# A change to a kernel

A Trainium2 kernel in raw Bass. Each change is traced through the code before it is run; then its result is given, and at the end why.

## The inputs

From the reference program:

~~~python
kernel_name = 'mk_gnn_preln_d4_gnn_r32_426ea2'
~~~

The reference program's inputs, by name, type and shape:

~~~text
x: float32 [3125, 128]
src: int32 [50000]
dst: int32 [50000]
edge_attr_64: float32 [50000, 64]
L0_gnn_W: float32 [128, 128]
L0_gnn_b: float32 [128]
L0_gnn_gamma: float32 [128]
L0_gnn_beta: float32 [128]
L1_gnn_Wq: float32 [128, 128]
L1_gnn_bq: float32 [128]
L1_gnn_Wk: float32 [128, 128]
L1_gnn_bk: float32 [128]
L1_gnn_Wv: float32 [128, 128]
L1_gnn_bv: float32 [128]
L1_gnn_We: float32 [64, 128]
L1_gnn_Wskip: float32 [128, 128]
L1_gnn_bskip: float32 [128]
L1_gnn_g1: float32 [128]
L1_gnn_b1: float32 [128]
L1_gnn_g2: float32 [128]
L1_gnn_b2: float32 [128]
L1_gnn_Wf1: float32 [128, 512]
L1_gnn_bf1: float32 [512]
L1_gnn_Wf2: float32 [512, 128]
L1_gnn_bf2: float32 [128]
L2_gnn_fc1_w: float32 [384, 128]
L2_gnn_attn_l1: float32 [3, 128]
L2_gnn_attn_r1: float32 [3, 128]
L2_gnn_res1_w: float32 [384, 128]
L2_gnn_bias1: float32 [3, 128]
L2_gnn_fc2_w: float32 [128, 384]
L2_gnn_attn_l2: float32 [1, 128]
L2_gnn_attn_r2: float32 [1, 128]
L2_gnn_res2_w: float32 [128, 384]
L2_gnn_bias2: float32 [1, 128]
L3_gnn_Wl0: float32 [128, 128]
L3_gnn_Wr0: float32 [128, 128]
L3_gnn_b0: float32 [128]
L3_gnn_g0: float32 [128]
L3_gnn_be0: float32 [128]
L3_gnn_rm0: float32 [128]
L3_gnn_rv0: float32 [128]
L3_gnn_Wl1: float32 [128, 128]
L3_gnn_Wr1: float32 [128, 128]
L3_gnn_b1: float32 [128]
L3_gnn_g1: float32 [128]
L3_gnn_be1: float32 [128]
L3_gnn_rm1: float32 [128]
L3_gnn_rv1: float32 [128]
~~~

## The kernel

This version passes the check below. Parts that the changes do not touch are left out, as marked.

~~~python
from contextlib import ExitStack
import concourse.bass as bass
import numpy as np
from concourse import mybir
F32 = mybir.dt.float32
BF16 = mybir.dt.bfloat16
I32 = mybir.dt.int32
ALU = mybir.AluOpType
ACT = mybir.ActivationFunctionType
AX_X = mybir.AxisListType.X
P = 128
N, E, D, ED = 3125, 50000, 128, 64
# ... lines 13 to 18 left out
GC = 4
NG = -(-E // (P * GC))
CH = NG * GC
# ... lines 22 to 24 left out
H1, C1 = 8, 16
# ... lines 26 to 29 left out
BANK = 512
UNROLL = 4
WEIGHTED = {"attn": (H1, C1, 0.25), "gat1": (H2, D, 1.0), "gat2": (1, D, 1.0)}
PASSES = tuple(WEIGHTED)
# ... lines 34 to 50 left out
NPR = NG // 2
PB = 2 * GC
# ... lines 53 to 67 left out
def groups_by(b):
    return max(0, b - SAME0) * NG // (NB - SAME0)
# ... lines 70 to 72 left out
assert NG % 2 == 0 and CH % QA == 0 and CQ <= P
def width(name):
    return WEIGHTED[name][0] * (WEIGHTED[name][1] + 1)
class Count:
    def __init__(self, sem, passes, n):
        self.sem = sem
        self.base = {p: n * i for i, p in enumerate(passes)}
    def at(self, p, i, back=0):
        return self.base[p] + i - back + 1
class RingSignal:
    def __init__(self, sems, passes, dmas=1, n=NG):
# ... lines 84 to 91 left out
    def at(self, p, g, before=0):
        return (g // self.ring + 1 - before) * self.each + self.base[p][g % self.ring]
# ... lines 94 to 99 left out
    def at(self, name, turn=0):
        return self.base + self.index[name] + turn * self.n
def ticks(stages):
    for i in range(-2, NPR + 2):
        for what, per, off in stages:
            n = per * i + off
            if 0 <= n < (NG if per == 2 else NPR):
# ... lines 107 to 109 left out
        self.sem, self.n, self.place, self.seq = sem, 0, {}, {}
# ... lines 111 to 119 left out
    def at(self, stage, name, j=NJ - 1):
        return self.place[stage, name, j]
# ... lines 122 to 125 left out
def gnn_stack_kernel(nc, out, x, src, dst, edge_attr_64, **w):
    ctx = ExitStack()
    with ctx:
        def sb(name, shape, dt=F32):
            return ctx.enter_context(nc.sbuf_tensor(name, shape, dt))
        def sem(name):
            return ctx.enter_context(nc.semaphore(name))
# ... lines 133 to 139 left out
        same_hbm = hbm("same_hbm", [NG, P, GC * P], BF16)
        q_tab = hbm("q_tab", [NP, D])
        row_tab = {"attn": hbm("t_attn", [NP, 2 * D]), "gat1": hbm("t_gat1", [NP, D + H2]),
                   "gat2": hbm("t_gat2", [NP, D + 1])}
        adj_hbm = hbm("adj_hbm", [NC, P, KEYS * P], BF16)
        starts = {"attn": hbm("starts_q", [EP + NP, D]), "gat1": hbm("starts_er1", [EP + NP, H2]),
                  "gat2": hbm("starts_er2", [EP + NP, 2])}
        er_tab = {"gat1": hbm("er_gat1", [NP, H2]), "gat2": hbm("er_gat2", [NP, 2])}
        ends = {p: hbm(f"ends_{p}", [EP + P + CH, width(p)]) for p in PASSES}
        ident = sb("ident", [P, P])
# ... lines 150 to 159 left out
        span_m = sb("span_m", [H1, 4, CH])
        spread = sb("spread", [H1, P])
# ... lines 162 to 207 left out
        rec = sb("rec", [P, 2, NT * H1])
# ... lines 209 to 211 left out
        er_all = {"gat1": sb("er_all1", [P, NT, H2]), "gat2": sb("er_all2", [P, NT, 2])}
# ... lines 213 to 224 left out
        def place(at, parts, *dims):
            n = int(np.prod(dims))
            letters = "abcd"[:len(dims)]
            return arena[0:parts, at:at + n].rearrange(f"p ({' '.join(letters)}) -> p {' '.join(letters)}",
                                                       **dict(zip(letters, dims)))
# ... lines 230 to 238 left out
        brk_b = place(27180, PB * H1, UNROLL, P + 1)
        fwd = place(27696, PB * H1, 2, P)
        mx = place(27952, PB * H1, 2, P)
        edge_m = place(28208, PB * H1, NPR, 2)
# ... lines 243 to 247 left out
        y_attn = place(3400, P, NT, D)
        yt_attn = place(6600, P, NP)
        hid = place(9800, P, FF // P, NP)
        tab_attn = place(22600, P, NT, D + H2)
        tab_gat1 = place(9700, P, NT, D + 1)
        at_gat1 = place(12925, P, H2, NP)
        neg_b = place(22525, P, 2, H2, TURN * P)
        pos_b = place(25597, P, 2, H2, TURN * P)
        first_rows = place(23384, CQ, QA, D)
        er_r = place(23896, CQ, QA, P * H2)
        goes_on = place(25432, CQ, QA, P)
        r_rows = place(9700, CQ, QA, wide_w)
        z_rows = place(11748, CQ, QA, wide_w)
        f_rows = place(13296, CQ, QA, wide_w)
        ex_sb = place(14844, P, 4, CH)
# ... lines 263 to 271 stand in the diff
        adj_v = 2 * KEYS * P // 2
        xs0 = carve(arena, {"xs": (P, (NT, XW), BF16)}, adj_v)["xs"]
        vrow_at = adj_v + NT * XW // 2
        hn = carve(arena, {"hn": (P, (NT, D), F32)}, vrow_at)["hn"]
        work_at = vrow_at + NC * DG * D
        adj = carve(arena, {"adj": (P, (2, KEYS, P), BF16)})["adj"]
        adj_end = adj[:, (NC - 1) % 2, :, :].rearrange("p k s -> p (k s)")[:, 0:KEYS * LAST]
        early_steps = carve(arena, {"es": (P, (NC, P), I32), "ed": (P, (NC, P), I32), "key_i": (P, (NC, P), I32),
                                    "lo_s": (P, (NC, P), F32)}, vrow_at)
        es, ed, key_i, lo_s = (early_steps[k] for k in ("es", "ed", "key_i", "lo_s"))
        look = carve(arena, {"cmp": (P, (NC, CH - 1), F32), "val_i": (P, (CH,), I32), "val_f": (P, (CH,), F32),
                             }, 8000)
        cmp, val_i, val_f = (look[k] for k in ("cmp", "val_i", "val_f"))
        work = carve(arena, {"iota_rep": (P, (P, BATCH), BF16), "lo_t": (P, (NC, P), BF16), "key_t": (P, (NC, P), BF16),
# ... lines 286 to 317 left out
        logit = sb("logit", [P, 2, PB * H1])
        dif = sb("dif", [P, 2, PB * H1])
# ... lines 320 to 326 left out
        ps = ctx.enter_context(nc.psum_tensor("ps", [P, 8 * BANK], F32))
        def bank(b, n=1):
            return ps[:, b * BANK:(b + n) * BANK]
# ... lines 330 to 341 left out
        wp = tuple(WEIGHTED)
        rows_in = RingSignal([sem(f"rows_in{i}") for i in range(RB)], wp, GC)
        starts_in = RingSignal([sem(f"starts_in{i}") for i in range(4)], ("attn",))
        attr_in = RingSignal([sem(f"attr_in{i}") for i in range(4)], ("attn",))
        brk_in = RingSignal([sem(f"brk_in{i}") for i in range(4)], wp, n=NPR)
# ... lines 347 to 350 left out
        same_done = Count(sem("same_done"), ("gcn",), NG)
# ... lines 352 to 371 left out
        attr_t_done = Count(sem("attr_t_done"), ("attn",), NG)
        attr_sb_done = Count(sem("attr_sb_done"), ("attn",), NG)
        e_done = Count(sem("e_done"), ("attn",), NG)
        kve_done = Count(sem("kve_done"), ("attn",), NG)
        prod_done = Count(sem("prod_done"), wp, NG)
        logit_done = Count(sem("logit_done"), wp, NG)
        logit_t_done = Count(sem("logit_t_done"), wp, NPR)
        fwd_done = Count(sem("fwd_done"), wp, NPR)
        max_done = Count(sem("max_done"), wp, NPR)
        max_t_done = Count(sem("max_t_done"), wp, NPR)
        kept_done = Count(sem("kept_done"), wp, NPR)
        dif_done = Count(sem("dif_done"), wp, NPR)
        exp_done = Count(sem("exp_done"), wp, NPR)
        msg_done = Count(sem("msg_done"), wp, NG)
        same_f_done = Count(sem("same_f_done"), wp, NG)
        sum_done = Count(sem("sum_done"), wp, NG)
        evac_done = Count(sem("evac_done"), wp, NG)
        half_sum = Count(sem("half_sum"), ("gat1",), NG)
        half_evac = Count(sem("half_evac"), ("gat1",), NG)
        dst_done = Count(sem("dst_done"), ("attn",), NG)
        edge_m_ps = sem("edge_m_ps")
        span_dve, span_exp, span_set = sem("span_dve"), sem("span_exp"), sem("span_set")
        spread_ps = sem("spread_ps")
        col_ps, col_ex, col_done, col_back, col_out = (sem(f"col_{k}") for k in ("ps", "ex", "done", "back", "out"))
# ... lines 396 to 422 left out
        act_o.lay("gat2", ("sda", 0), ("mid", 1), ("apa", 0), ("hi", 0))
        dve_o.lay("gat2", ("den", 0), ("rec", 0), ("num", 0), ("yr", 0), ("xad", 0), ("bna", 0), ("aga", 0), ("r1", 1),
# ... lines 425 to 439 left out
        for p in ("gcn",) + PASSES + ("sage1", "sage2"):
            if p in WEIGHTED:
# ... lines 442 to 449 left out
        bnd_c, s_bnd = own_chain("s_bnd", ["ps", "sb", "link", "cont"])
        wt_c, s_wts = own_chain("s_wts", ["ps", "sb"])
        bn_c, s_bn = own_chain("s_bn", ["var", "sd", "rs", "a", "b1", "b2", "b3"])
        in_c, s_in = own_chain("s_in", ["ps", "by_dl", "tiny", "read", "cum_ps", "tot", "cum", "max", "scan", "ex", "last"])
# ... lines 454 to 466 left out
        def count(j):
            return TURNS[j][1] - TURNS[j][0]
        def part(ap, t):
            return ap[:, t * P:(t + 1) * P]
        def split_of(j, s):
            return xs0[:, TURNS[j][0]:TURNS[j][1], s * D:(s + 1) * D]
        def split_at(order, b):
            return [(step, j) for step, j in order.seq["n0"]
                    if SPLIT_AT[step] + 3 * j // 2 == b]
        def nodes_of(ap, j):
            return ap[..., TURNS[j][0] * P:TURNS[j][1] * P]
        def units(ch):
            return slice(ch * DG, ch * DG + (DG if ch < NC - 1 else 1))
        def rows_of(ch):
# ... lines 481 to 488 stand in the diff
            heads, cols, _ = WEIGHTED[p]
            return 1 if p == "attn" else heads
        cols_of, at_cols = {}, 0
        for p in PASSES:
            cols_of[p] = at_cols
            at_cols += col_chunks(p) + 1
        def col_at(p, ch):
            return cols_of[p] + ch + 1
        SPAN_STEPS = 5
        span_of, at_span = {}, 0
        for p in PASSES:
            span_of[p] = at_span + SPAN_STEPS
            at_span += SPAN_STEPS + 3 * (col_chunks(p) + 1)
        def span_end(p):
# ... lines 503 to 509 left out
        def _(sp):
# ... lines 511 to 597 left out
            for g in range(NG):
                store_same(g)
                if g + UNROLL < NG:
# ... lines 601 to 603 left out
                elif g in (71, 73):
                    p = ("gat1", "gat2")[(g - 71) // 2]
# ... lines 606 to 634 left out
            def edge_pass(p):
                c = chains["x_" + p]
                W = width(p)
                heads = WEIGHTED[p][0]
# ... lines 639 to 655 left out
                def load_breaks(i):
                    if i >= UNROLL:
                        sp.wait_ge(max_done.sem, max_done.at(p, i, UNROLL))
                    v = breaks[i * PB:(i + 1) * PB, 0:P + 1].rearrange("k (a e) -> k a e", a=1)
                    sp.dma_start(brk_b[0:PB * heads, i % UNROLL, :],
                                 v.to_broadcast([PB, heads, P + 1])).then_inc(brk_in.of(i), 16)
# ... lines 662 to 674 left out
                for g in range(NG):
# ... lines 676 to 678 left out
                for g in (NG - 2, NG - 1):
# ... lines 680 to 682 left out
                load(z_rows[:, :, 0:W], v[:, :, 0, :])
                load(f_rows[:, :, 0:W], v[:, :, P - 1, :])
# ... lines 685 to 687 left out
                load(ends[p][EP + P:EP + P + CH, :].rearrange("(a t) c -> t a c", a=QA), r_rows[:, :, 0:W])
# ... lines 689 to 693 left out
                store_row(node_rows(row_tab["attn"], j), tiles(tab_gcn, j)[:, :, D:3 * D])
            edge_pass("attn")
            for j in range(NJ):
                sp.wait_ge(dve_o.sem, dve_o.at("attn", "el", j))
                store_row(node_rows(row_tab["gat1"], j), tiles(tab_attn, j))
                store_row(node_rows(er_tab["gat1"], j), tiles(er_all["gat1"], j))
            edge_pass("gat1")
            for j in range(NJ):
                sp.wait_ge(feat_out, TURNS[j][1])
                store_row(node_rows(row_tab["gat2"], j), tiles(tab_gat1, j))
                store_row(node_rows(er_tab["gat2"], j), tiles(er_all["gat2"], j))
            edge_pass("gat2")
# ... lines 706 to 724 left out
        def _(pool):
# ... lines 726 to 728 left out
            g.memset(ident[:, :], 0.0)
# ... lines 730 to 746 left out
            g.affine_select(out=ident[:, :], in_=ident[:, :], compare_op=ALU.not_equal, fill=1.0, base=0,
# ... lines 748 to 752 left out
            with pool.If(unsorted_pool > 0):
# ... lines 754 to 769 left out
                with pool.Fori(0, NG) as i:
# ... lines 771 to 792 left out
                pool.wait_ge(s_sort_dma, 16 * (5 + NG * (3 * GC + 1) + 3))
# ... lines 794 to 834 left out
                    pool.wait_ge(dve_o.sem, dve_o.at("attn", "el", j - 2))
                    scatter("gat1", j - 2)
            def edge_pass(p):
# ... lines 838 to 844 left out
                for n in range(NG):
                    if p == "attn" and n >= AHEAD:
                        pool.wait_ge(dst_done.sem, dst_done.at(p, n, AHEAD))
                    elif p != "attn" and n >= BEHIND:
                        pool.wait_ge(sum_done.sem, sum_done.at(p, n, BEHIND))
                    if n >= RB:
                        pool.wait_ge(rows_in.of(n), rows_in.at(p, n, 1))
                        pool.wait_ge(msg_done.sem, msg_done.at(p, n, RB))
# ... lines 853 to 870 left out
                pool.wait_ge(dve_o.sem, dve_o.at("attn", "el", j))
                scatter("gat1", j)
            edge_pass("gat1")
            for j in range(NJ):
                pool.wait_ge(feat_out, TURNS[j][1])
                scatter("gat2", j)
            edge_pass("gat2")
        @block.scalar
        def _(act):
# ... lines 880 to 928 left out
            def keys_copied(c0, c1, lo_bank, key_bank):
                for k, (tile, b) in enumerate(((lo_t, lo_bank), (key_t, key_bank))):
                    act.wait_ge(keys_ps, (1 if c0 == 0 else 3) + k)
                    copy(tile[:, c0:c1, :].rearrange("p c s -> p (c s)"), ps[:, b * BANK:b * BANK + (c1 - c0) * P])\
# ... lines 933 to 976 left out
            def edge_pass(p):
                W = width(p)
                heads, nc_, scale = WEIGHTED[p]
                v_out = ends[p][0:EP, :].rearrange("(g k p) c -> g p k c", k=GC, p=P)
                def store_ends(g):
                    if p == "gat1":
                        act.wait_ge(half_evac.sem, half_evac.at(p, g))
                    act.wait_ge(evac_done.sem, evac_done.at(p, g))
                    act.dma_start(v_out[g], o_b[:, g % 2, 0:GC * W].rearrange("p (k c) -> p k c", k=GC))\
# ... lines 986 to 991 left out
                def keep_max(i):
                    act.wait_ge(max_done.sem, max_done.at(p, i))
                    copy(edge_m[0:PB * heads, i, :], mx[0:PB * heads, i % 2, ::P - 1]).then_inc(kept_done.sem, 1)
                def exps(i):
                    act.wait_ge(dif_done.sem, dif_done.at(p, i))
# ... lines 997 to 999 left out
                    o = msg[:, s0:s0 + 2, 0:GC * W].rearrange("p s (k c) -> p s k c", k=GC)[:, :, :, heads * nc_:W]
                    if p != "attn":
                        a.activation(bank(0)[:, 0:PB * heads], dif[:, i % 2, 0:PB * heads], ACT.Exp, scale=scale)
# ... lines 1003 to 1012 left out
                def evac(g):
                    o = o_b[:, g % 2, 0:GC * W].rearrange("p (k c) -> p k c", k=GC)
                    if g >= 2:
                        act.wait_ge(ends_out.of(g), ends_out.at(p, g, 1))
                    if p == "gat1":
                        act.wait_ge(half_sum.sem, half_sum.at(p, g))
                        copy(o[:, 0:2, :], sum_banks(2 * g)[:, :, 0:W]).then_inc(half_evac.sem, 1)
                        act.wait_ge(sum_done.sem, sum_done.at(p, g))
                        copy(o[:, 2:4, :], sum_banks(2 * g + 1)[:, :, 0:W]).then_inc(evac_done.sem, 1)
                    else:
                        act.wait_ge(sum_done.sem, sum_done.at(p, g))
                        s = bank(4, 2).rearrange("p (b c) -> p b c", c=BANK) if p == "attn" else sum_banks(g)
                        copy(o.rearrange("p (b k) c -> p b k c", b=2),
                             s.rearrange("p b (k c) -> p b k c", k=2)[:, :, :, 0:W]).then_inc(evac_done.sem, 1)
                if p in er_all:
# ... lines 1028 to 1030 left out
                    copy(er_c[:, :, 0:n].rearrange("p t c -> p c t"),
                         ps[:, 0:n * BANK].rearrange("p (c t) -> p c t", c=n)[:, :, 0:CH]).then_inc(s_steps, 1)
# ... lines 1033 to 1039 left out
                a.activation(ex_h[0:heads, :, :], ex_h[0:heads, :, :], ACT.Exp, scale=scale).then_inc(span_exp, 1)
                def out_rows(ch):
                    act.wait_ge(col_back, col_at(p, ch))
                    b = bank(ch % 2)[0:CQ, :]
                    if ch == 0:
                        copy(r_rows[:, :, heads * nc_:W], b[:, 0:QA * heads].rearrange("t (a h) -> t a h", a=QA)).then_inc(col_out, 1)
# ... lines 1046 to 1102 left out
                    act.wait_ge(pe_o.sem, pe_o.at("attn", f"f{o}", j))
# ... lines 1104 to 1115 left out
                act.wait_ge(pe_o.sem, pe_o.at("gat1", "tr", j))
# ... lines 1117 to 1120 left out
                    act.wait_ge(pe_o.sem, pe_o.at("gat1", "lin", j))
                    if j >= 2:
                        act.wait_ge(dve_o.sem, dve_o.at("gat1", "elu", j - 2))
# ... lines 1124 to 1131 left out
                act.wait_ge(act_o.sem, act_o.at("gat1", "neg", j))
# ... lines 1133 to 1135 left out
            edge_pass("gat2")
# ... lines 1137 to 1146 left out
            in_turns(act_o, "gat2", sda=deviation("gat2", 0, "aga"), mid=middle("gat2"),
                     apa=normed("gat2", 0, "nma", x_sb, h_sb, ACT.Relu), hi=high("gat2", act_o, "apa"))
# ... lines 1149 to 1164 left out
        def _(pe):
            mm = nc.tensor.matmul
            c = chains["prep"]
            pe.wait_ge(s_steps, c.at("look_ps"))
            mm(ps[0:1, 0:1], falls[:, :], ones[0:CQ, 0:1], start=True, stop=True).then_inc(s_steps, 1)
            pe.wait_ge(s_steps, c.at("sort_pool"))
            unsorted_pe = pe.value_load(unsorted_i[0:1, 0:1], min_val=0, max_val=EP)
            with pe.If(unsorted_pe > 0):
                for step, mat in (("pre", upper), ("tot", ones)):
                    pe.wait_ge(s_sort, sort_c.at(step))
                    for n0 in range(0, NP, BANK):
                        n1 = min(n0 + BANK, NP)
                        i = mm(ps[:, n0:n1], mat[:, :], held[:, n0:n1], start=True, stop=True)
# ... lines 1178 to 1180 left out
            for a in range(QA):
                mm(ps[:, a * CQ:(a + 1) * CQ], src_rf[:, a, :], ident[0:CQ, 0:CQ], start=True, stop=True)
                i = mm(ps[:, BANK + a * CQ:BANK + (a + 1) * CQ], dst_rf[:, a, :], ident[0:CQ, 0:CQ], start=True, stop=True)
            i.then_inc(s_steps, 1)
            pe.wait_ge(s_steps, c.end)
            mm(ps[:, 2 * BANK:2 * BANK + CH], bc(ident[:, 0:1], [P, P]), dst_f[:, :], start=True, stop=True)\
                .then_inc(last_ps, 1)
            for a in range(QA):
                mm(ps[0:CQ, 6 * BANK + 400 + a:6 * BANK + 401 + a], dst_f[:, a * CQ:(a + 1) * CQ], ident[:, P - 1:P],
                   start=True, stop=True)
            mm(ps[0:H1, 6 * BANK:6 * BANK + CH], bc(ident[:, P - 1:P], [P, H1]), dst_f[:, :], start=True, stop=True)
            mm(ps[0:H1, 7 * BANK + 64:7 * BANK + 64 + CH], bc(ident[:, 0:1], [P, H1]), dst_f[:, :], start=True, stop=True)\
                .then_inc(s_bnd, 1)
            pe.wait_ge(step_cmp, 1)
            for turn in range(HTURNS):
                slot, n = turn % 2, min(WIDE, CH - turn * WIDE)
                pe.wait_ge(s_hot, turn + 1)
                for k in range(n):
                    i = mm(bank(7)[:, 0:NT], hot_lo[:, slot, :, k], hot_hi[:, slot, :, k],
# ... lines 1200 to 1202 left out
            def keys_of(c0, c1, lo_bank, key_bank):
                for tile, b in ((lo_s, lo_bank), (key_i, key_bank)):
                    for ch in range(c0, c1):
                        at = b * BANK + (ch - c0) * P
                        i = nc.tensor.transpose(ps[:, at:at + P], tile[:, ch, :].bitcast(F32) if tile is key_i else tile[:, ch, :],
                                                ident[:, :])
                    i.then_inc(keys_ps, 1)
            keys_of(0, SOON, 0, 1)
            def spmm(ch, dl):
# ... lines 1212 to 1218 left out
                for t in range(NT):
                    lhs = adj[:, ch % 2, t * DG + dl, :] if ch < NC - 1 else adj_end[:, t * P:(t + 1) * P]
                    i = mm(bank(4 + n % 4)[:, 0:3 * D + 1], lhs, xs0[:, t, 0:3 * D + 1], start=t == 0, stop=t == NT - 1)
                i.then_inc(spmm_done, 1)
            pe.wait_ge(keys_t, 2)
            for b in range(NB):
# ... lines 1225 to 1227 left out
                for e in range(BATCH):
                    at = (b % 2 * 2 + e // 4) * BANK + e % 4 * KEYS
                    i = mm(ps[:, at:at + KEYS], hot_e[:, b % 3, :, e], hot_k[:, b % 3, :, e], start=True, stop=True)
# ... lines 1231 to 1238 left out
            def degrees(ch):
                for half in range(2):
                    a0, a1 = max(SPAN[ch][0], half * HALF), min(SPAN[ch][1], (half + 1) * HALF)
                    if a0 < a1:
                        off = SPAN_AT[ch] - SPAN[ch][0]
                        g0 = half * HALF
                        i = mm(bank(2 + half)[0:DG, a0 - g0:a1 - g0], vdeg[:, ch, :], sel_b[:, off + a0:off + a1],
# ... lines 1246 to 1261 left out
            def in_degrees():
                pe.wait_ge(s_in, in_c.at("tiny"))
                for t in range(NT):
                    m = min(P, NGRP * DG - t * P)
                    i = mm(bank(7)[0:m, t:t + 1], by_dl[:, :, :].rearrange("d g e -> d (g e)")[:, t * P:t * P + m],
                           ones[0:DG, 0:1], start=True, stop=True)
                i.then_inc(s_in, 1)
            def in_sums():
                pe.wait_ge(s_in, in_c.at("cum_ps"))
                mm(bank(6)[:, 0:NT], upper[:, :], deg[:, 1, :], start=True, stop=True)
                mm(bank(6)[:, 32:32 + NT], ones[:, :], deg[:, 1, :], start=True, stop=True).then_inc(s_in, 1)
            def pick(i, p):
# ... lines 1274 to 1278 left out
                for half in range(2):
# ... lines 1280 to 1282 left out
                    for dl in range(DG):
# ... lines 1284 to 1293 left out
                        for ch in use:
# ... lines 1295 to 1300 left out
                            for s, l in enumerate(lhs):
                                i_ = mm(bank(half * 4 + dl)[:, a0 - g0:a1 - g0], l, sel_of[p][:, off + a0:off + a1],
# ... lines 1303 to 1306 left out
            def stream(i):
                for n, (ch, t0, t1) in enumerate(PIECE):
                    u = i * NPIECE + n
                    pe.wait_ge(adj_in[u % RING], 16 * (u // RING + 1))
                    if ch == 0:
                        stage = "gat2" if i == 0 else "sage1"
# ... lines 1313 to 1315 left out
                    for t in range(t0, t1):
                        for dl in range(DG if ch < NC - 1 else 1):
                            at = ((t - t0) * DG + dl if ch < NC - 1 else t - t0) * P
                            m = mm(bank(ch % 2 * 4 + dl)[:, 0:3 * D], ring[:, u % RING, at:at + P],
                                   xs1[:, t, :, :].rearrange("p s c -> p (s c)"), start=t == 0, stop=t == NT - 1)
                    m.then_inc(spmm_done, 1)
            def edge_pass(p):
                W = width(p)
                heads, cols, _ = WEIGHTED[p]
                kh = PB * heads
                n_er = starts[p].shape[1]
                if p in er_all:
                    cs = chains["s_" + p]
                    pe.wait_ge(s_steps, cs.at("er_ps"))
                    for a in range(QA):
                        for h in range(n_er):
                            i = nc.tensor.transpose(ps[:, h * BANK + a * CQ:h * BANK + (a + 1) * CQ],
                                                    er_r[:, a, h:P * n_er:n_er], ident[0:CQ, 0:CQ])
                    i.then_inc(s_steps, 1)
                    pe.wait_ge(s_steps, cs.end)
                def attr_t(g):
# ... lines 1337 to 1339 left out
                    for k in range(GC):
                        i = nc.tensor.transpose(bank(0)[0:ED, k * P:(k + 1) * P], at_b[:, g % UNROLL, k, :], ident[:, :])
                    i.then_inc(attr_t_done.sem, 1)
                def edge_terms(g):
# ... lines 1344 to 1346 left out
                    for k in range(GC):
                        i = mm(bank((1, 6)[g % 2])[:, k * D:(k + 1) * D], at_t[:, g % 2, k * P:(k + 1) * P], w_e[:, :],
                               start=True, stop=True)
                    i.then_inc(e_done.sem, 1)
                def dst_rows(g):
# ... lines 1352 to 1354 left out
                    pe.wait_ge(starts_in.of(g), starts_in.at(p, g))
                    for k in range(GC):
                        i = mm(bank((3, 7)[g % 2])[:, k * D:(k + 1) * D], same_f[:, g % RB, k, :],
                               q_b[:, g % UNROLL, k, :], start=True, stop=True)
                    i.then_inc(dst_done.sem, 1)
                def logit_t(i):
                    pe.wait_ge(logit_done.sem, logit_done.at(p, 2 * i + 1))
                    if i >= 1:
                        pe.wait_ge(fwd_done.sem, fwd_done.at(p, i, 1))
                    nc.tensor.transpose(bank(TURN_BANK[p])[0:kh, 0:P], logit[:, i % 2, 0:kh], ident[:, :])\
                        .then_inc(logit_t_done.sem, 1)
                def max_t(i):
                    pe.wait_ge(max_done.sem, max_done.at(p, i))
                    if i >= 1:
# ... lines 1369 to 1386 stand in the diff
                        i = mm(o, same_f[:, g % RB, k, :], msg[:, g % 4, k * W:(k + 1) * W], start=True, stop=True)
                        if p == "gat1" and k == 1:
                            i.then_inc(half_sum.sem, 1)
                    i.then_inc(sum_done.sem, 1)
                if p == "attn":
                    ticks([(logit_t, 1, -1), (sums, 2, -4), (attr_t, 2, 2), (edge_terms, 2, 1), (dst_rows, 2, 1),
# ... lines 1393 to 1408 stand in the diff
                        pe.wait_ge(span_dve, span_end(p))
                        pe.wait_ge(evac_done.sem, evac_done.at(p, NG - 1))
                    else:
                        pe.wait_ge(col_ex, col_at(p, ch - 1) - PASSES.index(p) - 1)
                    for e in range(4):
                        if p == "attn":
                            lhs = spread[:, :]
                        else:
                            lhs = bc(ident[0:heads, ch - 1:ch], [heads, P])
                        i = mm(bank(4 + e)[:, 0:CH], lhs, ex_h[0:heads, e, :], start=True, stop=True)
                    i.then_inc(spread_ps, 1)
                def cols_in(ch):
                    if ch == 0:
                        pe.wait_ge(span_set, PASSES.index(p) + 1)
                        pe.wait_ge(s_steps, chains["x_" + p].at("r_out"))
                    elif ch >= 2:
                        pe.wait_ge(col_done, col_at(p, ch - 1))
                    for s, t in enumerate((z_rows, f_rows)):
                        for a in range(QA):
                            if ch == 0:
                                o, src_v = bank(s)[0:heads, a * CQ:(a + 1) * CQ], t[:, a, heads * cols:W]
                            elif p == "attn":
# ... lines 1431 to 1433 left out
                            i = nc.tensor.transpose(o, src_v, ident[0:CQ, 0:CQ])
                    i.then_inc(col_ps, 1)
                def back(ch):
# ... lines 1437 to 1439 left out
                    for a in range(QA):
                        if ch == 0:
                            i = nc.tensor.transpose(bank(0)[0:CQ, a * heads:(a + 1) * heads],
                                                    t_den[0:heads, a * CQ:(a + 1) * CQ], ident[0:heads, 0:heads])
                        else:
                            i = nc.tensor.transpose(bank(ch % 2)[0:CQ, a * P:(a + 1) * P],
                                                    t_col[:, ch - 1, a * CQ:(a + 1) * CQ], ident[:, :])
# ... lines 1447 to 1455 left out
            def transposed(stage, src, b, after, free):
                def step(j):
                    after(j)
                    free(j)
                    for k, t in enumerate(range(*TURNS[j])):
                        i = nc.tensor.transpose(part(bank(b(j)), k), src[:, t, :], ident[:, :])
# ... lines 1462 to 1475 left out
            def weights_turned():
                pe.wait_ge(s_wt, WTS)
                for i in range(16):
                    mm(bank(4 + i // 4)[:, i % 4 * D:(i % 4 + 1) * D], raw[:, i, :], ident[:, :], start=True, stop=True)
                for h in range(H2):
                    for l in range(2):
                        mm(bank(2)[:, l * H2 + h:l * H2 + h + 1], raw[:, h, :], a1[:, l, h:h + 1], start=True, stop=True)
                    i = mm(bank(3)[:, 2 * h:2 * h + 2], raw[:, 6 + h, :], a2[:, :], start=True, stop=True)
                i.then_inc(s_wts, 1)
            def lin(j):
                of_act("gcn", "scl", 2)(j)
                for k, t in enumerate(range(*TURNS[j])):
                    i = mm(part(bank(j % 2), k), part(agg_t, t), w0[:, :], start=True, stop=True)
# ... lines 1489 to 1491 left out
                elif j == 2:
                    pe.wait_ge(s_wts, wt_c.end)
            def qkv(j):
                of_act("gcn", "hc")(j)
                of_dve("gcn", "skp", 1)(j)
                for k, t in enumerate(range(*TURNS[j])):
                    i = mm(bank(4 + k), part(ht_gcn, t), w_qkvs[:, :], start=True, stop=True)
# ... lines 1499 to 1504 left out
            def ffn1(o):
                def step(j):
                    of_act("attn", "yc")(j)
                    of_act("attn", f"g{o}", 1)(j)
                    mm(bank(1 + o)[:, 0:count(j) * P], w_f1[:, o * P:(o + 1) * P], nodes_of(yt_attn, j), start=True, stop=True)\
                        .then_inc(pe_o.sem, 1)
                return step
            def ffn2(j):
                of_act("attn", "g3")(j)
                of_dve("attn", "z", 1)(j)
                for k, t in enumerate(range(*TURNS[j])):
                    for o in range(4):
                        i = mm(part(bank(5), k), part(hid[:, o, :], t), w_f2[:, o, :], start=o == 0, stop=o == 3)
                i.then_inc(pe_o.sem, 1)
            def elr(j):
                of_act("attn", "hc")(j)
                of_dve("attn", "el", 1)(j)
                for k, t in enumerate(range(*TURNS[j])):
                    i = mm(bank(7)[:, k * 6:(k + 1) * 6], part(h_flat, t), u1[:, :, :].rearrange("p l h -> p (l h)"),
# ... lines 1524 to 1529 left out
            def heads_t(j):
                of_dve("gat1", "num")(j)
                of_act("gat1", "tc", 1)(j)
                for h in range(H2):
                    for k, t in enumerate(range(*TURNS[j])):
                        i = nc.tensor.transpose(part(bank(h), k), agg_of("gat1")[:, t, h * D:(h + 1) * D], ident[:, :])
                i.then_inc(pe_o.sem, 1)
            def heads_lin(j):
                of_act("gat1", "tc")(j)
                of_act("gat1", "pos", 1)(j)
                for h in range(H2):
                    o = bank(3 + h)[:, 0:count(j) * P]
                    mm(o, fc1_t[:, h, :], nodes_of(at_gat1[:, h, :], j), start=True, stop=False)
                    i = mm(o, res1_t[:, h, :], nodes_of(h_flat, j), start=False, stop=True)
                i.then_inc(pe_o.sem, 1)
            def feat(j):
                of_dve("gat1", "elu")(j)
                for k, t in enumerate(range(*TURNS[j])):
                    if t >= 2:
                        pe.wait_ge(feat_out, t - 1)
                    for h in range(H2):
                        i = mm(bank(6 + t % 2)[:, 0:2 * D + 2], part(pos_b[:, j % 2, h, :], k), w2[:, h, :],
# ... lines 1552 to 1554 left out
            edge_pass("gat2")
            for i, p in enumerate(("sage1", "sage2")):
                stream(i)
                pick(1 + i, p)
                def node_lin(name, after, lhs, b, rhs, freed):
                    def step(j):
                        after(j)
                        freed(j)
                        for k, t in enumerate(range(*TURNS[j])):
                            m = mm(part(bank(b), k), lhs(j, k, t), rhs, start=True, stop=True)
# ... lines 1565 to 1572 left out
        def _(dve):
# ... lines 1574 to 1594 left out
            v.tensor_copy(unsorted_i[:, :], ps[0:1, 0:1]).then_inc(s_steps, 1)
            dve.wait_ge(s_steps, c.at("sort_pool"))
            unsorted_dve = dve.value_load(unsorted_i[0:1, 0:1], min_val=0, max_val=EP)
            with dve.If(unsorted_dve > 0):
# ... lines 1599 to 1610 left out
                tt(run[:, :], ps[:, 0:NP], held[:, :], ALU.subtract).then_inc(s_sort_dve, 1)
# ... lines 1612 to 1614 left out
                v.tensor_tensor_scan(held[:, :], bc(ones[:, 0:1], [P, NP]), ps[:, 0:NP], 0.0, ALU.mult, ALU.add)\
                    .then_inc(s_sort_dve, 1)
                dve.wait_ge(s_sort_dve, CH + 3)
                tt(held[:, :], held[:, :], ps[:, 0:NP], ALU.subtract).then_inc(s_sort_dve, 1)
# ... lines 1619 to 1643 left out
            v.tensor_copy(dst_f[:, :], ps[:, BANK:BANK + CH]).then_inc(s_steps, 1)
            v.tensor_copy(src_i[:, :], ps[:, 0:CH])
            v.tensor_copy(dst_i[:, :], ps[:, BANK:BANK + CH]).then_inc(s_small, 1)
# ... lines 1647 to 1650 left out
            v.tensor_copy(val_i[:, :], ps[:, 2 * BANK:2 * BANK + CH]).then_inc(step_cmp, 1)
# ... lines 1652 to 1694 left out
                def at(t):
                    return t[:, c0:c1, :]
# ... lines 1697 to 1722 left out
            v.tensor_copy(dst_fl[:, 0, :], bank(6)[0:H1, 0:CH])
            v.tensor_copy(dst_fl[:, 1, :], bank(7)[0:H1, 64:64 + CH]).then_inc(s_bnd, 1)
# ... lines 1725 to 1755 left out
            def spans(k):
# ... lines 1757 to 1762 left out
                else:
                    dve.wait_ge(s_bnd, bnd_c.end)
                    ts(span_m[:, 2:4, :], span_m[:, 0:2, :], -1.0, BIG, ALU.add, ALU.mult)
                    v.tensor_copy(spread[:, :].rearrange("h (g c) -> h g c", c=C1),
                                  bc(ident[0:H1, 0:H1].rearrange("h (g c) -> h g c", c=1), [H1, H1, C1]))
# ... lines 1768 to 1847 left out
            for half in range(2):
                i = tt(by_dl[:, half * HALF:(half + 1) * HALF, :],
                       bc(bank(2 + half)[0:DG, 0:HALF].rearrange("d (g e) -> d g e", e=1), [DG, HALF, DG]),
                       bc(ident[0:DG, 0:DG].rearrange("d (g e) -> d g e", g=1), [DG, HALF, DG]), ALU.mult)
# ... lines 1852 to 1920 left out
            def edge_pass(p):
                W = width(p)
                heads, nc_, _ = WEIGHTED[p]
                kh = PB * heads
                def terms(g):
# ... lines 1926 to 1945 left out
                    if i >= 2:
                        dve.wait_ge(logit_t_done.sem, logit_t_done.at(p, i, 2))
                        dve.wait_ge(dif_done.sem, dif_done.at(p, i, 2))
# ... lines 1949 to 1956 left out
                def maxima(i):
# ... lines 1958 to 1962 left out
                    b = brk_b[0:kh, i % UNROLL, :]
                    v.tensor_tensor_scan(fwd[0:kh, s, :], b[:, 0:P], bank(TURN_BANK[p])[0:kh, 0:P][:, ::-1], -BIG, ALU.add, ALU.max)\
                        .then_inc(fwd_done.sem, 1)
                    dve.wait_ge(fwd_done.sem, fwd_done.at(p, i))
                    if i >= 2:
                        dve.wait_ge(max_t_done.sem, max_t_done.at(p, i, 2))
                        dve.wait_ge(kept_done.sem, kept_done.at(p, i, 2))
                    v.tensor_tensor_scan(mx[0:kh, s, :], b[:, P:0:-1], fwd[0:kh, s, ::-1], -BIG, ALU.add, ALU.max)\
                        .then_inc(max_done.sem, 1)
                def difs(i):
# ... lines 1973 to 1975 left out
                    tt(dif[:, i % 2, 0:kh], logit[:, i % 2, 0:kh], bank(TURN_BANK[p])[:, 256:256 + kh], ALU.subtract)\
                        .then_inc(dif_done.sem, 1)
                def messages(g):
                    r = g % RB
                    dve.wait_ge(exp_done.sem, exp_done.at(p, g // 2))
                    m = msg[:, g % 4, 0:GC * W].rearrange("p (k c) -> p k c", k=GC)
                    e = m[:, :, heads * nc_:W].rearrange("p k (h c) -> p k h c", c=1)
# ... lines 1983 to 1990 left out
                    tt(m[:, :, 0:heads * nc_].rearrange("p k (h c) -> p k h c", h=heads), rows_v, e, ALU.mult).then_inc(msg_done.sem, 1)
                if p != "attn":
                    cs, n = chains["s_" + p], starts[p].shape[1]
                    dve.wait_ge(s_steps, cs.at("er_scan"))
                    dve.wait_ge(s_firsts, firsts[p])
                    v.tensor_copy(er_r[:, :, (P - 1) * n:P * n], first_rows[:, :, 0:n])
                    ts(goes_on[:, :, :], goes_on[:, :, :], 0.0, None, ALU.is_equal).then_inc(er_flag, 1)
                    dve.wait_ge(er_flag, PASSES.index(p))
                    for a in range(QA):
                        for h in range(n):
                            er_h = er_r[:, a, h:P * n:n][:, ::-1]
                            last = v.tensor_tensor_scan(er_h, goes_on[:, a, :], er_h, 0.0, ALU.mult, ALU.add)
                    last.then_inc(s_steps, 1)
                    dve.wait_ge(s_steps, cs.end)
                ticks([(maxima, 1, -1), (terms, 2, 0), (difs, 1, -1), (terms, 2, 1), (messages, 2, -2), (messages, 2, -1)])
                k0 = span_end(p) - SPAN_STEPS
# ... lines 2007 to 2016 stand in the diff
                tt(ex(0)[:, 0:1], R[:, 0:1], R[:, 0:1], ALU.subtract)
                tt(ex(3)[:, 0:1], R[:, 0:1], R[:, 0:1], ALU.subtract)
                tt(ex(1), last_v, R, ALU.subtract)
                v.tensor_copy(M[:, 0:1], lpen[:, 0:1])
                tt(M[:, 1:CH], R[:, 0:CH - 1], lpen[:, 1:CH], ALU.add).then_inc(span_dve, 1)
                after(2)
                tt(M, M, first_v, ALU.max).then_inc(span_dve, 1)
                after(3)
                tt(ex(2), first_v, M, ALU.subtract)
                tt(ex(3)[:, 1:CH], R[:, 0:CH - 1], M[:, 1:CH], ALU.subtract).then_inc(span_dve, 1)
                after(4)
                ts(ex_h[0:heads, :, :], ex_h[0:heads, :, :], 0.0, None, ALU.min).then_inc(span_set, 1)
                dve.wait_ge(span_exp, PASSES.index(p) + 1)
                tt(ex_h[0:heads, ::3, :], ex_h[0:heads, ::3, :], span_m[0:heads, 0:2, :], ALU.mult).then_inc(span_dve, 1)
                after(5)
                steps = 5
                for ch in range(col_chunks(p) + 1):
                    if ch == 0:
                        e, z, f = ex_h[0:heads, :, :], bank(0)[0:heads, 0:CH], bank(1)[0:heads, 0:CH]
# ... lines 2036 to 2103 left out
            def weighted(p):
                heads, nc_, _ = WEIGHTED[p]
# ... lines 2106 to 2125 left out
                    o = tiles(y_attn, j).rearrange("p k (h c) -> p k h c", h=heads) if p == "attn" else n
# ... lines 2127 to 2130 left out
                dve.wait_ge(pe_o.sem, pe_o.at("attn", "elr", j))
                el_v = bank(7)[:, 0:count(j) * 2 * H2].rearrange("p (k l h) -> p k l h", l=2, h=H2)
                v.tensor_copy(tiles(tab_attn, j)[:, :, D:D + H2], el_v[:, :, 0, :])
                v.tensor_copy(tiles(er_all["gat1"], j), el_v[:, :, 1, :]).then_inc(dve_o.sem, 1)
            def zed(j):
                dve.wait_ge(dve_o.sem, dve_o.at("attn", "bf", j))
# ... lines 2137 to 2152 left out
                dve.wait_ge(act_o.sem, act_o.at("gat1", "ex", j))
# ... lines 2154 to 2156 left out
            def tables(j):
                for t in range(*TURNS[j]):
# ... lines 2159 to 2161 left out
                    v.tensor_copy(er_all["gat2"][:, t, :], f[:, D:D + 2])
                    tt(h_sb[:, t, :], f[:, D + 2:2 * D + 2], rows["L2_gnn_bias2"][:, :], ALU.add).then_inc(feat_out, 1)
            in_turns(dve_o, "gat1", **weighted("gat1"), elu=elu, out=tables)
            edge_pass("gat2")
# ... lines 2166 to 2178 left out
            in_turns(dve_o, "gat2", **weighted("gat2"),
                     yr=by_turn(dve_o, "gat2", "num", lambda j: tiles(agg_of("gat2"), j)[:, :, 0:D],
                                lambda j: tiles(agg_of("gat2"), j)[:, :, 0:D], on(h_sb), ALU.add),
                     xad=by_turn(dve_o, "gat2", "yr", on(x_sb), lambda j: tiles(agg_of("gat2"), j)[:, :, 0:D], on(x_sb), ALU.add),
                     bna=stats("gat2", 0, x_sb, "xad"), aga=joined("gat2", 0, "bna"), rsa=inverse("gat2", 0, "sda"),
                     nma=offset("gat2", 0, "rsa"), r1=split1("gat2", "hi"), r2=split2("gat2"))
# ... lines 2185 to 2238 left out
~~~

## The check

Each version is built for the chip and then run in the instruction-level simulator with its race detector on. The run must end, and the outputs must be finite and agree with the reference within bounds. A version can fail by a data race, a semaphore race, a deadlock, NaN or inf, wrong values, a read of memory that it has not written, or a refusal by the build. The simulator fills memory that was never written with NaN and refuses most reads of bytes that still belong to an earlier tile.

## Change 1, to the kernel above

~~~diff
--- before.py
+++ after.py
@@ -263,9 +263,9 @@
         u_col = place(16412, P, CH)
         s_col = place(16804, P, CH)
         t_col = place(17196, P, H2, CH)
-        ex_h = place(18372, H1, 4, CH)
-        run_m = place(19940, H1, CH)
-        top_m = place(20332, H1, CH)
+        ex_h = place(0, H1, 4, CH)
+        run_m = place(1568, H1, CH)
+        top_m = place(1960, H1, CH)
         u_den = place(20724, H1, CH)
         s_den = place(21116, H1, CH)
         t_den = place(21508, H1, CH)
@@ -481,8 +481,11 @@
             return v_late[:, ch % 2, 0:(DG if ch < NC - 1 else 1), :]
         SUM_BANKS = (4, 6, 1)
         TURN_BANK = {"attn": 2, "gat1": 3, "gat2": 3}
+        def sum_bank(i):
+            return SUM_BANKS[i % 3 if i < 2 * NG - 2 else i - (2 * NG - 2)]
         def sum_banks(i):
-            return bank(SUM_BANKS[i % 3], 2).rearrange("p (b c) -> p b c", c=BANK)
+            return bank(sum_bank(i), 2).rearrange("p (b c) -> p b c", c=BANK)
+        EDGE_BANKS = {"attn": (0, 1), "gat1": (2, 3), "gat2": (2, 3)}
         def agg_of(p):
             return agg[:, 0:NT * width(p)].rearrange("p (t c) -> p t c", t=NT)
         def col_chunks(p):
@@ -1369,18 +1372,34 @@
                         pe.wait_ge(dif_done.sem, dif_done.at(p, i, 1))
                     nc.tensor.transpose(bank(TURN_BANK[p])[:, 256:256 + kh], mx[0:kh, i % 2, :], ident[0:kh, 0:kh])\
                         .then_inc(max_t_done.sem, 1)
+                def block_maxima():
+                    pe.wait_ge(kept_done.sem, kept_done.at(p, NPR - 1))
+                    if p != "attn":
+                        pe.wait_ge(dif_done.sem, dif_done.at(p, NPR - 1))
+                        pe.wait_ge(evac_done.sem, evac_done.at(p, NG - 3))
+                    for s in range(2):
+                        for k in range(PB):
+                            i = mm(bank(EDGE_BANKS[p][s])[0:heads, k:CH:PB], ident[0:kh, k * heads:(k + 1) * heads],
+                                   edge_m[0:kh, :, s], start=True, stop=True)
+                    i.then_inc(edge_m_ps, 1)
                 def sums(g):
+                    if g == NG - 2:
+                        block_maxima()
                     pe.wait_ge(msg_done.sem, msg_done.at(p, g))
                     if p != "attn":
                         pe.wait_ge(same_f_done.sem, same_f_done.at(p, g))
                     free = {"attn": 1, "gat1": 2, "gat2": 3}[p]
                     if g >= free:
                         pe.wait_ge(evac_done.sem, evac_done.at(p, g, free))
+                    if p == "gat1" and g == NG - 1:
+                        pe.wait_ge(half_evac.sem, half_evac.at(p, g, 1))
                     for k in range(GC):
                         if p == "gat1":
-                            if k == 2 and g >= 1:
+                            if k == 2 and g == NG - 1:
+                                pe.wait_ge(evac_done.sem, evac_done.at(p, g, 1))
+                            elif k == 2 and g >= 1:
                                 pe.wait_ge(half_evac.sem, half_evac.at(p, g, 1))
-                            o = bank(SUM_BANKS[(2 * g + k // 2) % 3] + k % 2)[:, 0:W]
+                            o = bank(sum_bank(2 * g + k // 2) + k % 2)[:, 0:W]
                         else:
                             b = 4 + k // 2 if p == "attn" else SUM_BANKS[g % 3] + k // 2
                             o = bank(b)[:, (k % 2) * 256:(k % 2) * 256 + W]
@@ -1393,16 +1412,8 @@
                            (max_t, 1, -1), (sums, 2, -3), (attr_t, 2, 3), (edge_terms, 2, 2), (dst_rows, 2, 2)])
                 else:
                     ticks([(logit_t, 1, -1), (sums, 2, -4), (max_t, 1, -1), (sums, 2, -3)])
-                pe.wait_ge(kept_done.sem, kept_done.at(p, NPR - 1))
                 if p == "gat1":
                     pe.wait_ge(half_evac.sem, half_evac.at(p, NG - 1))
-                elif p == "gat2":
-                    pe.wait_ge(evac_done.sem, evac_done.at(p, NG - 1))
-                for s in range(2):
-                    for k in range(PB):
-                        i = mm(bank(s)[0:heads, k:CH:PB], ident[0:kh, k * heads:(k + 1) * heads], edge_m[0:kh, :, s],
-                               start=True, stop=True)
-                i.then_inc(edge_m_ps, 1)
                 def spread_of(ch):
                     if ch == 1:
                         pe.wait_ge(span_exp, PASSES.index(p) + 1)
@@ -2007,10 +2018,11 @@
                 def after(n):
                     dve.wait_ge(span_dve, k0 + n)
                 cont, link, cpen, lpen = (span_m[0:heads, k, :] for k in range(4))
-                last_v, first_v = bank(0)[0:heads, 0:CH], bank(1)[0:heads, 0:CH]
+                last_v, first_v = (bank(b)[0:heads, 0:CH] for b in EDGE_BANKS[p])
                 R, M = run_m[0:heads, :], top_m[0:heads, :]
                 ex = lambda k: ex_h[0:heads, k, :]
                 dve.wait_ge(edge_m_ps, PASSES.index(p) + 1)
+                dve.wait_ge(msg_done.sem, msg_done.at(p, NG - 1))
                 v.tensor_tensor_scan(R, cpen, last_v, -BIG, ALU.add, ALU.max).then_inc(span_dve, 1)
                 after(1)
                 tt(ex(0)[:, 1:CH], R[:, 0:CH - 1], R[:, 1:CH], ALU.subtract)
~~~

### Trace

1. The hunks in order.
 - `ex_h`, `run_m` and `top_m` move from arena columns 18372, 19940 and 20332 to 0, 1568 and 1960. All three lie on partitions 0 to 7.
 - New `sum_bank(i)` feeds `sum_banks`, and new `EDGE_BANKS` names PSUM banks (0,1) for attn and (2,3) for gat1 and gat2.
 - PE: the block-maxima matmuls move into `block_maxima()`, called from `sums` at g = NG-2. New waits appear for g = NG-1 in gat1.
 - PE: the old block after the ticks goes, with its `kept_done` wait and gat2's `evac_done(NG-1)` wait. gat1's `half_evac` wait stays.
 - DVE: `last_v` and `first_v` come from `EDGE_BANKS`, and a `msg_done` wait for NG-1 is added.

2. Constants. NG = ceil(50000/512) = 98, CH = 392, NPR = 49, PB = 8. The strided output `k:CH:PB` gives 49 columns, matching the 49 columns of `edge_m[0:kh, :, s]`. For k = 0..7 it fills all 392 columns of one bank, under 512. The `start=True` matmuls into one bank clear bits only, not data, as the Trainium skill's PSUM page says, and nothing accumulates there, so the interleaving keeps its values.

3. When does `block_maxima` run? Tick i runs `logit_t(i-1)`, `sums(2i-4)`, `max_t(i-1)`, `sums(2i-3)`, with i from -2 to 50. `sums(96)` falls at i = 50 and `max_t(48)` at i = 49, so every turn transpose is already issued. In attn, `attr_t`, `edge_terms` and `dst_rows` for g = 97 are issued earlier still. PE has only sums 96 and 97 left behind the block.

4. Can the waits be met?
 - `kept_done` for 48 needs `max_done` for 48, which DVE signals at its tick 49 after `logit_t(48)`.
 - `dif_done` for 48 needs `max_t(48)`, already issued.
 - `evac_done` for 95 needs `sum_done` for 95, from `sums(95)` at PE tick 49.
 DVE does `messages(96)` and `messages(97)` at tick 49, waiting on `exp_done` for 48; none of these needs sums 96. The ACT tick list is left out. A deadlock would need `evac(96)` queued ahead of `keep_max(48)`, and no printed line shows that.

5. Attn, banks 0 and 1: are they free with only the `kept_done` wait? Bank 0 holds the `attr_t` result, whose copy precedes `edge_terms` through `attr_sb_done`. Bank 1 holds the edge terms of even g, last g = 96, consumed before the logits. `logit_t(48)` waits for `logit_done` at 97; then come maxima 48 and `kept_done`. That chain leads from the last logits to the wait. Some intermediate readers sit in omitted lines, but the consumed values must precede the logits. Sums in attn use `b = 4 + k // 2`, so banks 4 and 5 stay apart from DVE's reads of 0 and 1.

6. gat2, banks 2 and 3. `SUM_BANKS[g % 3]`: g = 95 gives 1,2; g = 96 gives 4,5; g = 97 gives 6,7. Bank 2's last use is g = 95, covered by `evac_done.at(p, NG - 3)`. Bank 3 is the turn bank: logit transpose 48 is read by maxima, and columns 256 on are read by `difs(48)`; the `dif_done` wait covers both. ACT's exponent scratch is in bank 0, a different bank. Neither sums 96 nor 97 touches 2 or 3 while DVE reads them. ACT `sum_banks(g)` has g at most 97, below 194, so its bank remains `g % 3`.

7. gat1. Half index i = 2g + k//2:
 - g = 94: 188 to bank 1, 189 to 4
 - g = 95: 190 to 6, 191 to 1
 - g = 96: 192 to 4, 193 to 6
 - g = 97: 194 to `SUM_BANKS[0]` = 4, 195 to `SUM_BANKS[1]` = 6.
 So banks 1,2 are last used by half 191, released by `evac_done` for 95, which `block_maxima` awaits.

8. Reuse in gat1's tail. At g = 96, half 192 follows 189, under `evac_done` for 94 (free = 2); half 193 follows 190, under `half_evac` for 95. At g = 97, half 194 follows 192, so it needs `half_evac` for 96: the added line before the k loop gives exactly `at(p, 97, 1)`. Half 195 follows 193 and needs `evac_done` for 96: the new k == 2 branch gives that. ACT reaches `evac_done` for 96 after `sum_done` for 96, already in flight, so there is no circle. ACT's evacuations call `sum_banks(2 * g)` and `sum_banks(2 * g + 1)`, using the same function, so both engines agree. PE on 4,5 while ACT reads 6,7 is no bank collision.

9. What did the removed gat2 wait on `evac_done(NG-1)` protect later? `spread_of(1)` writes banks 4 to 7 and still has `evac_done.at(p, NG - 1)`, along with `span_dve` at `span_end(p)`. `cols_in(0)` writes banks 0 and 1 after `span_set`. In attn, DVE's last read of those banks is `tt(ex(2), first_v, M, ...)`, whose `span_dve` tick is awaited by `after(4)` before `span_set`. In gat, ACT's bank 0 scratch must be finished: the new `msg_done` wait follows `messages(97)`, which waited on `exp_done` for 48. Bank 1 was evacuated for g = 95. These accesses are ordered. The banks of `cols_in` for ch of 1 or more are left out, but they come behind the same PE wait.

10. DVE operands: `tensor_tensor_scan` takes `cpen` from SBUF and `last_v` from PSUM. `tt(M, M, first_v)` and `tt(ex(2), first_v, M)` have one PSUM input each, within the one-PSUM-input limit of the PSUM page. Start partition 0 everywhere. `edge_m_ps` is raised once per pass and awaited at index + 1, from PE alone. The own-queue read-after-write steps keep their `after` waits.

11. The arena move: new columns 0 to 2351. Printed neighbours are `y_attn` from 3400, `yt_attn` from 6600, the tables from 9700 and `brk_b` from 27180. `adj` also starts at 0, in a far-off phase. Widths give 25 × 136 = 3400 and 25 × 387 = 9675, so `agg` plausibly sits at column 0, though its line is left out. If so, would its next load overwrite `ex_h` too early? PE reads `ex_h` in the last `spread_of`; that feeds `col_ex`, the columns, `back`, `r_rows` and the store into `ends`, from which the sums are read. A load dependent on those rows is later than all `ex_h` readers. The old `agg` is consumed before the tables that the next pass gathers.

12. Does a streaming buffer (`msg`, `same_f`, `o_b`) still live in columns 0 to 2351 while sums 96 and 97 run? DVE now writes `run_m` and `ex_h` while PE may still read `msg` and ACT may still write `o_b`. The placements are left out. If they overlapped, this would be a data race. The printed lines show no overlap. It stays the main open risk.

13. Does the next pass write anything into `ex_h` while the old one is read? DVE's writes come after `edge_m_ps` of the next pass, long after the column chain ended. `ex_h` column 0 of slots 0 and 3 is still written by the two `tt` subtractions before the exponent, so nothing unwritten is read.

14. Weighing. Bank rotation, the early maxima and their waits all close. The riskiest printed access is the write of banks 2 and 3 in gat1 ahead of sums 96, closed by `evac_done.at(p, NG - 3)` with `dif_done.at(p, NPR - 1)` and by `sum_bank` steering 194 to bank 4. The leftover doubt is a race over arena columns 0 to 2351 in unseen placements, then a deadlock by ACT's unseen order. The forecast is a pass.

Verdict before the run: it passes the check (chance of passing: 77 in 100).

### Result

The version passed the check. It also gave the right result on a Trainium2 chip.

## Why change 1 passed

A near version failed with a data race:

~~~text
PsumBankConflict: PSUM bank conflict (core 0): PE WRITE(ps) and the earlier Activation WRITE(ps) both use PSUM bank 0, partitions 0-31, and nothing orders them: the earlier instruction is Activation instruction #1641 and engine PE is only synchronized with Activation instructions through #1640.
Prior Instruction I-10846 : ACT Activation wait:S[sum_done]>=192 out=[dt.float32@ps_set:[[4096, 128], [1, 24]]] in=[dt.float32@dif_set:[[128, 128], [1, 24]], 0, 1, 0] func=ActivationFunctionType.Exp 
[cut]
~~~

From that version to this one:

~~~diff
--- before.py
+++ after.py
@@ -482,9 +482,9 @@
         SUM_BANKS = (4, 6, 1)
         TURN_BANK = {"attn": 2, "gat1": 3, "gat2": 3}
+        def sum_bank(i):
+            return SUM_BANKS[i % 3 if i < 2 * NG - 2 else i - (2 * NG - 2)]
         def sum_banks(i):
-            return bank(SUM_BANKS[i % 3], 2).rearrange("p (b c) -> p b c", c=BANK)
-        EDGE_AT = {"attn": (0, BANK), "gat1": (64, 3 * BANK), "gat2": (64, 3 * BANK)}
-        def edge_bank(p, s):
-            return ps[0:WEIGHTED[p][0], EDGE_AT[p][s]:EDGE_AT[p][s] + CH]
+            return bank(sum_bank(i), 2).rearrange("p (b c) -> p b c", c=BANK)
+        EDGE_BANKS = {"attn": (0, 1), "gat1": (2, 3), "gat2": (2, 3)}
         def agg_of(p):
             return agg[:, 0:NT * width(p)].rearrange("p (t c) -> p t c", t=NT)
@@ -1375,8 +1375,10 @@
                 def block_maxima():
                     pe.wait_ge(kept_done.sem, kept_done.at(p, NPR - 1))
-                    pe.wait_ge(dif_done.sem, dif_done.at(p, NPR - 1))
+                    if p != "attn":
+                        pe.wait_ge(dif_done.sem, dif_done.at(p, NPR - 1))
+                        pe.wait_ge(evac_done.sem, evac_done.at(p, NG - 3))
                     for s in range(2):
                         for k in range(PB):
-                            i = mm(edge_bank(p, s)[:, k:CH:PB], ident[0:kh, k * heads:(k + 1) * heads],
+                            i = mm(bank(EDGE_BANKS[p][s])[0:heads, k:CH:PB], ident[0:kh, k * heads:(k + 1) * heads],
                                    edge_m[0:kh, :, s], start=True, stop=True)
                     i.then_inc(edge_m_ps, 1)
@@ -1390,9 +1392,13 @@
                     if g >= free:
                         pe.wait_ge(evac_done.sem, evac_done.at(p, g, free))
+                    if p == "gat1" and g == NG - 1:
+                        pe.wait_ge(half_evac.sem, half_evac.at(p, g, 1))
                     for k in range(GC):
                         if p == "gat1":
-                            if k == 2 and g >= 1:
+                            if k == 2 and g == NG - 1:
+                                pe.wait_ge(evac_done.sem, evac_done.at(p, g, 1))
+                            elif k == 2 and g >= 1:
                                 pe.wait_ge(half_evac.sem, half_evac.at(p, g, 1))
-                            o = bank(SUM_BANKS[(2 * g + k // 2) % 3] + k % 2)[:, 0:W]
+                            o = bank(sum_bank(2 * g + k // 2) + k % 2)[:, 0:W]
                         else:
                             b = 4 + k // 2 if p == "attn" else SUM_BANKS[g % 3] + k // 2
@@ -2013,5 +2019,5 @@
                     dve.wait_ge(span_dve, k0 + n)
                 cont, link, cpen, lpen = (span_m[0:heads, k, :] for k in range(4))
-                last_v, first_v = edge_bank(p, 0), edge_bank(p, 1)
+                last_v, first_v = (bank(b)[0:heads, 0:CH] for b in EDGE_BANKS[p])
                 R, M = run_m[0:heads, :], top_m[0:heads, :]
                 ex = lambda k: ex_h[0:heads, k, :]
~~~

In gat1 and gat2, ACT's `exps` writes a scratch result, `a.activation(bank(0)[:, 0:PB * heads], dif...)`, with a scale. The early `block_maxima` waits for `kept_done` and `dif_done`, but `exps(48)` itself starts only after `dif_done`, so neither wait covers it.

The near version put gat1's first maxima at column 64, bank 0. Its message names that pair: a PE write and the Activation `Exp` write, 24 columns wide (8 times 3 heads, so gat1), in bank 0. Disjoint columns did not help; the skill's PSUM page sets the rule by bank and quadrant.

Here `EDGE_BANKS` gives gat1 and gat2 banks (2, 3). Attn keeps (0, 1), and the printed scratch `Exp` is under `if p != "attn"`. Bank 2 was a sum bank, so its last use, g = 95, is released by `evac_done.at(p, NG - 3)`; bank 3's transposes are released by `kept_done` and `dif_done`.

In gat1 half 194 would by `i % 3` return to banks 1 and 2, and the maxima lie in banks 2 and 3. `sum_bank` sends 194 to bank 4 and 195 to bank 6, and the added `half_evac` and `evac_done` waits for g = 96 cover those reuses.

The trace in hindsight. The forecast was right. Steps 6 to 8 decided it: ACT's scratch is in bank 0 while the maxima sit in 2 and 3, and halves 190 to 195 recount to banks 6, 1, 4, 6, 4, 6. Step 6 gave the bank 0 scratch only one short sentence, though it is what the near version hit. Step 4 (ACT's tick order), step 5 (intermediate readers), step 9 (what `exp_done` follows), step 11 (`agg` at column 0) and step 12 (placements of `msg` and `o_b`) rested on left-out lines. The pass settles the deadlock and arena doubts for the simulator, and the chip run gave the right result.

To carry over. When PSUM writes are moved earlier past another engine's work, list every access to that bank still in flight, scratch outputs included, and check that a wait follows each one's completion rather than its input; separate columns of one bank and quadrant do not help.
